# A change to a kernel

A Trainium2 kernel in raw Bass. Each change is traced through the code before it is run; then its result is given, and at the end why.

## The kernel

This version passes the check below. Parts that the changes do not touch are left out, as marked.

~~~python
import concourse.bass as bass
from concourse import mybir
from contextlib import ExitStack
F32 = mybir.dt.float32
F16 = mybir.dt.float16
U32 = mybir.dt.uint32
ALU = mybir.AluOpType
ACT = mybir.ActivationFunctionType
AXX = mybir.AxisListType.X
P = 128
XS = 16.0
WS = 256.0
EPS = 1e-5
LN_CHAIN = 6
class Count:
    def __init__(self, value=0):
        self.value = value
    def take(self, n=1):
        now = self.value
        self.value = now + n
        return now
# ... lines 22 to 25 left out
def layernorm_factors(pool, link, stats, work, cst, rs, nb, n):
# ... lines 27 to 32 left out
    pool.tensor_tensor(a, d, d, ALU.mult)
    pool.tensor_scalar(m2, m2, 1.0 / n, EPS, ALU.mult, ALU.add)
    link(pool.tensor_scalar(s, s, -0.5, None, ALU.mult))
    link(pool.tensor_tensor(a, a, quarter, ALU.mult))
    link(pool.tensor_tensor(v, a, m2, ALU.add))
# ... lines 38 to 43 stand in the diff
    names += [(n, g) for g in (-2, -1) for n in "qk"]
    def side(g):
        b, j = divmod(g, 4)
        tiles = (4 * (b + 1) + 2 * (j % 2), 4 * (b + 1) + 2 * (j % 2) + 1)
        if b == B - 1:
            return [], []
        return tuple([("x", t), ("c", t)] if j < 2 else [("v", t)] for t in tiles)
    for g in range(steps):
# ... lines 52 to 56 left out
        if b:
            names.append(("oT", g - 4))
        first, second = side(g)
        names += first
        if j == 1 and b >= 2:
            names.append(("ranks", b - 2))
# ... lines 63 to 74 stand in the diff
    E, _, R = wu.shape
    HD = 64
    KC = D // P
    TT = S // P
    K = 2
# ... lines 80 to 82 left out
    TILES = B * TT
    SC2 = XS * XS
    SHIFT = 44.0
    QS = 1.0 / WS
    UR = 2 * P
    ROWS = B * S
# ... lines 89 to 94 stand in the diff
    PASSES = ((0, 0), (0, 1), (1, 0))
    xt = x.rearrange("b (t p) d -> b t p d", p=P)
    ct = ctx_in.rearrange("b (t p) d -> b t p d", p=P)
    out_t = out.rearrange("b (t p) d -> (b t) p d", p=P)
    out_rows = out.rearrange("b s d -> (b s) d")
    table = nc.dram_tensor("expert_rows", (E * REGION + P, ROW // 2), U32, kind="Internal").ap()
    fw_dram = {n: nc.dram_tensor(f"f{n}_split", (P, 2, E, D), F16, kind="Internal").ap() for n in "uvo"}
    uses = bank_uses(B, TT)
    use = {name: k for k, name in enumerate(uses)}
    hi_uses = {name: k for k, name in enumerate(n for n in uses if n[0] in ("x", "c", "v", "q", "k", "oT"))}
    ctx = ExitStack()
    with ctx:
        sb = lambda name, shape, dt=F32: ctx.enter_context(nc.sbuf_tensor(name, shape, dt))
        ps = lambda name, shape, dt=F32: ctx.enter_context(nc.psum_tensor(name, shape, dt))
        sem = lambda name: ctx.enter_context(nc.semaphore(name))
# ... lines 110 to 120 left out
        xn = sb("xn", [P, 2, D])
# ... lines 122 to 130 left out
        O = [sb(f"O{r}", [P, TT, D]) for r in range(2)]
        oT = (sb("oT_hi", [P, KC, P], F16), sb("oT_lo", [P, KC, P], F16))
        second = sb("second_norm", [P, RING * ROW + 4 * D + 2 * D + 4 * D], F16)
        at = Count()
        take = lambda n: second[:, at.take(n):at.value]
# ... lines 136 to 176 left out
        pos_st = sb("pos_staged", [P, 2, TK], U32)
        base = sb("base", [P, E])
        out_rank = sb("outsider_rank", [P, 2, K, E])
        out_pos = sb("outsider_places", [P, K, E], U32)
# ... lines 181 to 201 stand in the diff
        xg_words = xg.rearrange("p r k c -> p (r k) c").bitcast(U32).rearrange("p (r k) c -> p r k c", k=K)
        xg_head = xg[:, :, :, 0:HEAD].rearrange("p r k c -> p (r k) c").bitcast(F32)
        uT = heads[:, XG * K * ROW:XG * K * ROW + 8 * D].rearrange("p (r a n) -> p r a n", r=2, a=2)
# ... lines 205 to 223 left out
        prefix_st = sem("zero_rows_stored")
# ... lines 225 to 235 left out
        evacuated = sem("general_bank_evacuated")
# ... lines 237 to 241 left out
        st_filled = sem("scores_filled")
# ... lines 243 to 250 left out
        x2_st = [sem(f"x2_stored{k}") for k in range(2)]
# ... lines 252 to 264 left out
        outsider_st = sem("outsider_numbers_stored")
        pos_ready = sem("places_ready")
        scattered = [[sem(f"rows_scattered{r}{h}") for h in range(2)] for r in range(2)]
        fw_ld = [sem(f"f_weights_loaded{k}") for k in range(3)]
        fw_hi = sem("f_weight_hi_written")
# ... lines 270 to 277 stand in the diff
        w_sel = sem("unit_scales_ready")
        ids_ready = sem("unit_row_numbers_ready")
# ... lines 280 to 283 left out
        added = [sem(f"results_added{r}") for r in range(2)]
        QK_DMAS = 12
        STEPS = B * 4
# ... lines 287 to 298 left out
        def _(sp):
# ... lines 300 to 302 left out
            def arrange(g):
                s, _ = slot_and_use(g + 2)
                for n, (one, two) in (("q", (Q1, Q2)), ("k", (K1, K2))):
                    sp.wait_ge(evacuated, use[n, g] + 1)
# ... lines 307 to 313 left out
            def max_rows(g):
                s, _ = slot_and_use(g)
# ... lines 316 to 319 left out
            def load_residual(n):
                k = n % 2
                since(sp, x2_st[k], n // 2 * 16)
                since(sp, xn2_ready, 2 * (n - 1))
                sp.dma_start(X2[:, k, :], xt[n // TT, n % TT]).then_inc(x2_ld[k], 16)
            def store_x2(n):
                k = n % 2
                sp.wait_ge(evacuated, use["out", n] + 1)
                sp.dma_start(out_t[n], X2[:, k, :]).then_inc(x2_st[k], 16)
            def turn(n):
                k = n % 2
                sp.wait_ge(row_split, n + 1)
                if n >= 2:
                    sp.wait_ge(filled, use["logits", n - 2] + 1)
                for a in range(2):
                    sp.dma_start_transpose(x2T[:, k, a], row_part(n, a)).then_inc(x2_turned[k], 16)
# ... lines 336 to 370 left out
            def step(b, j):
# ... lines 372 to 397 left out
                if g == STEPS - 6:
                    sp.wait_ge(filled, use["k", g - 1] + 1)
                    sp.wait_ge(filled, use["c", TILES - 1] + 1)
# ... lines 401 to 405 left out
                if g == STEPS - 2:
                    sp.wait_ge(filled, use["k", STEPS - 3] + 1)
                    load_split("o")
# ... lines 409 to 439 stand in the diff
            links, holds = Count(0), Count(0)
            def link(ins):
                ins.then_inc(pool_chain, 1)
                pool.wait_ge(pool_chain, links.take() + 1)
            def hold():
                since(pool, held, holds.value)
                nc.gpsimd.tensor_tensor(junk[:], C["ones32"][:, 0:1], C["ones32"][:, 0:1], ALU.mult).then_inc(held, 1)
                holds.take()
            def factors(b):
                pool.wait_ge(stats_ready, (b + 1) * TT)
                layernorm_factors(nc.gpsimd, link, stats, work, C["ln"], rs[:], nb[:], D).then_inc(ln_ready, 1)
            def factors2(n):
                k = n % 2
                pool.wait_ge(x2_stat, n + 1)
                v, y, r_, b_ = (ln2[:, k, i:i + 1] for i in range(4))
                link(nc.gpsimd.tensor_scalar(v, mv[:, k, 1:2], EPS, None, ALU.add))
                link(nc.gpsimd.tensor_tensor(y, v, C["ln"][:, 1, 0:1], ALU.pow))
                link(nc.gpsimd.tensor_scalar(r_, y, XS, None, ALU.mult))
                nc.gpsimd.tensor_scalar(b_, mv[:, k, 0:1], r_, -1.0, ALU.mult, ALU.mult).then_inc(ln2_ready, 1)
            def add_bias(n):
                k = n % 2
                pool.wait_ge(x2_ld[k], (n // 2 + 1) * 16)
                nc.gpsimd.tensor_tensor(X2[:, k, :], X2[:, k, :], tgbo[:], ALU.add).then_inc(xb_ready, 1)
            def row_lo(n):
                pool.wait_ge(xn2_ready, 2 * n + 2)
                nc.gpsimd.tensor_tensor(row_part(n, 1), xn2, row_part(n, 0), ALU.subtract).then_inc(row_split, 1)
            def scatter(w, h):
                pool.wait_ge(pos_ready, w + 1)
                hold()
                for t in (2 * h, 2 * h + 1):
                    for k in range(K):
                        c = t * K + k
                        nc.gpsimd.indirect_dma_start(table, bass.IndirectOffsetOnAxis(pos_st[:, w % 2, c:c + 1], 0),
                                                     row_words[:, (TT * w + t) % RING, :], None) \
                            .then_inc(scattered[w % 2][h], 16)
# ... lines 475 to 490 left out
            nc.gpsimd.tensor_scalar(tgbo[:], tgbo[:], gate[:, 1:2], None, ALU.mult).then_inc(tgbo_ready, 1)
            pool.wait_ge(tgbo_ready, 1)
            pool.wait_ge(prefix_st, 16)
            def step(b, j):
# ... lines 495 to 499 left out
                for hh in range(2):
                    hd = b * HB + 2 * j + hh
                    for c in (2, 3):
                        pool.wait_ge(ph_ready, hd * 4 + c + 1)
                        nc.gpsimd.tensor_tensor(Pl[:, hh, c, :], P32[:, c, :], Ph[:, hh, c, :],
                                                ALU.subtract).then_inc(pl_pool, 1)
# ... lines 506 to 512 left out
                if j == 3 and b < B - 2:
                    factors(b + 2)
# ... lines 515 to 546 stand in the diff
                return G[:, use[name] % 2, :]
            def hi_part(name, dst, scale):
                act.wait_ge(filled, use[name] + 1)
                src = bank(name)
                if dst.shape[-1] != S:
                    src = src.rearrange("p (c n) -> p c n", c=dst.shape[1])
                nc.scalar.activation(dst, src, ACT.Copy, scale=scale).then_inc(hi_done, 1)
# ... lines 554 to 560 left out
            def exps(hd, hh, *which):
                for c in which:
                    act.wait_ge(st_filled, hd * 4 + c + 1)
# ... lines 564 to 582 left out
            def project_hi(n, g):
                if g > -2:
                    s, turn = slot_and_use(g + 1)
                    act.wait_ge(qk_dma[s], turn * QK_DMAS * 16)
                hi_part((n, g), native[n][0][:], QS)
            def normalise2(n):
                k = n % 2
                act.wait_ge(ln2_ready, n + 1)
                since(act, row_split, n)
                factor = dict(scale=ln2[:, k, 2:3], bias=ln2[:, k, 3:4])
                nc.scalar.activation(xn2, X2[:, k, :], ACT.Identity, **factor).then_inc(xn2_ready, 1)
                if n >= RING:
                    act.wait_ge(*scatters_of(n - RING))
                nc.scalar.activation(row_part(n, 0), X2[:, k, :], ACT.Identity, **factor).then_inc(xn2_ready, 1)
            def gap_exp(w):
                act.wait_ge(gap_ready, w + 1)
                nc.scalar.activation(gexp[:], gap[:], ACT.Exp).then_inc(exp_ready, 1)
# ... lines 600 to 652 left out
                if more:
                    side(ahead + 1)
# ... lines 655 to 667 stand in the diff
            def results(s):
                r = s % 2
                act.wait_ge(w_sel, s + 1)
                since(act, added[r], (s // 2 - 1) * 2 * 16)
                for k in range(K):
                    act.wait_ge(y_filled, s * K + k + 1)
                    nc.scalar.activation(y_sb[:, s % YR, k, :], Y[r][k], ACT.Identity,
# ... lines 675 to 680 stand in the diff
                    unit_hi(s + 1)
                act.wait_ge(s_done, s + 1)
                since(act, y_filled, (s - 1) * K)
                nc.scalar.activation(sT[0][:, s % 2 * UR:(s % 2 + 1) * UR], s32, ACT.Copy).then_inc(s_hi, 1)
# ... lines 685 to 688 left out
        def _(dve):
            links = Count(0)
            def link(ins):
                ins.then_inc(chain, 1)
                dve.wait_ge(chain, links.take() + 1)
            def bank(name):
                return G[:, use[name] % 2, :]
            def lo_part(name, dst, hi_view, scale):
                dve.wait_ge(hi_done, hi_uses[name] + 1)
                src = bank(name)
                if dst.shape[-1] != S:
                    src = src.rearrange("p (c n) -> p c n", c=dst.shape[1])
                nc.vector.scalar_tensor_tensor(out=dst, in0=src, scalar=scale, in1=hi_view,
                                               op0=ALU.mult, op1=ALU.subtract).then_inc(evacuated, 1)
# ... lines 703 to 741 left out
            def x2_rows(n):
                k = n % 2
                dve.wait_ge(filled, use["out", n] + 1)
                dve.wait_ge(xb_ready, n + 1)
                nc.vector.scalar_tensor_tensor(out=X2[:, k, :], in0=bank(("out", n)), scalar=gate[:, 2:3],
                                               in1=X2[:, k, :], op0=ALU.mult, op1=ALU.add).then_inc(evacuated, 1)
                dve.wait_ge(evacuated, use["out", n] + 1)
                link(nc.vector.bn_stats(row_stats[:], X2[:, k, :]))
                since(dve, ln2_ready, n - 1)
                nc.vector.bn_aggr(mv[:, k, :], row_stats[:]).then_inc(x2_stat, 1)
# ... lines 752 to 762 left out
            def take_logits(n):
                dve.wait_ge(filled, use["logits", n] + 1)
                nc.vector.tensor_scalar(lg[:, n % TT, :], bank(("logits", n))[:, 0:E], 1.0 / (XS * WS), None,
                                        ALU.mult).then_inc(evacuated, 1)
            def best_two(w):
# ... lines 768 to 783 left out
            def take_ranks(w):
                dve.wait_ge(filled, use["ranks", w] + 1)
                nc.vector.tensor_copy(rk[:].rearrange("p t e -> p (t e)"), bank(("ranks", w))[:, 0:(TT + 1) * E]) \
                    .then_inc(evacuated, 1)
            def places(w):
                dve.wait_ge(exp_ready, w + 1)
                link(nc.vector.tensor_scalar(den[:], gexp[:], 1.0, None, ALU.add))
                first, other = (w12[:, :, k:k + 1].rearrange("p t o -> p (t o)") for k in range(K))
                link(nc.vector.reciprocal(first, den[:]))
                dve.wait_ge(evacuated, use["ranks", w] + 1)
# ... lines 794 to 806 left out
                if w >= 2:
                    for h in range(2):
                        dve.wait_ge(scattered[w % 2][h], w // 2 * 2 * K * 16)
                nc.vector.tensor_copy(pos_st[:, w % 2], pos_f[:]).then_inc(pos_ready, 1)
            def outsiders():
                number = C["tokid"][:, 0:K].unsqueeze(2).to_broadcast([P, K, E])
                spare_place = C["spare_place"][:].rearrange("p (t e) -> p t e", e=E)
                list_row = C["start"][:].unsqueeze(1).to_broadcast([P, K, E])
                before, good = out_rank[:, 0], out_rank[:, 1]
                nc.vector.tensor_copy(out_head[:, :, 0:1].rearrange("p t o -> p (t o)"), C["tokid"][:, 0:K])
                link(nc.vector.tensor_tensor(before, rk[:, 0:K, :], number, ALU.subtract))
                nc.vector.tensor_scalar(good, both[:, 0:K, :], 1.0, None, ALU.is_lt)
                link(nc.vector.tensor_tensor(before, before, list_row, ALU.add))
                link(nc.vector.tensor_scalar(before, before, -1.0, float(ROW // 8), ALU.add, ALU.mult))
# ... lines 821 to 873 stand in the diff
                turned_lo(n)
                weight_lo("qkvo"[n], n)
# ... lines 876 to 879 left out
            nc.vector.tensor_scalar(gate[:, 2:3], gate[:, 1:2], 1.0 / (XS * WS), None, ALU.mult).then_inc(gate_ready, 1)
            dve.wait_ge(tanh2_done, 1)
            nc.vector.tensor_scalar(gate2[:, 2:3], gate2[:, 1:2], 1.0 / (XS * WS), None, ALU.mult).then_inc(gate_ready, 1)
            nc.vector.tensor_copy(base[:], C["start"][:]).then_inc(gate_ready, 1)
# ... lines 884 to 886 left out
            nc.vector.scalar_tensor_tensor(out=Wg[1][:], in0=g_stage[:], scalar=WS, in1=Wg[0][:], op0=ALU.mult,
                                           op1=ALU.subtract).then_inc(gw_ready, 1)
# ... lines 889 to 899 left out
            dve.wait_ge(prefix_st, 16)
            def step(b, j):
# ... lines 902 to 955 left out
                    side(ahead + 1)
                if j == 1 and b >= 2:
# ... lines 958 to 977 stand in the diff
            def unit_weights(s):
# ... lines 979 to 995 stand in the diff
                if s < UNITS - 1:
                    unit_lo(s + 1)
                dve.wait_ge(a_done, s + 1)
                dve.wait_ge(v_filled, s + 1)
                nc.vector.scalar_tensor_tensor(out=s32, in0=th, scalar=XS * 0.5 / (XS * WS) ** 2,
                                               in1=Vp, op0=ALU.mult, op1=ALU.mult).then_inc(s_done, 1)
                dve.wait_ge(s_hi, s + 1)
                half = slice(s % 2 * UR, (s % 2 + 1) * UR)
                nc.vector.tensor_tensor(sT[1][:, half], s32, sT[0][:, half], ALU.subtract).then_inc(s_lo, 1)
                if s < UNITS - 1:
# ... lines 1006 to 1014 stand in the diff
                for n in range(n0, n1):
                    a, m = parts[n]
# ... lines 1017 to 1020 left out
            def transposes(name, src):
                g = bank(name)
                for c in range(KC):
                    last = nc.tensor.transpose(g[:, c * P:(c + 1) * P], src[:, c * P:(c + 1) * P], C["ident"][:])
                last.then_inc(filled, 1)
# ... lines 1026 to 1039 left out
            def row_max_scores(g, k):
                s, turn = slot_and_use(g)
# ... lines 1042 to 1080 left out
            def out_project(n):
                g = bank(("out", n))
                pe.wait_ge(evacuated, use["oT", n] + 1)
                product(g, split_parts(lambda a, c: oT[a][:, c, :],
                                       lambda m, c: W["o"][m][:, c, :])).then_inc(filled, 1)
            def logits(n):
                g = bank(("logits", n))
                k = n % 2
                pe.wait_ge(x2_turned[k], (n // 2 + 1) * 32)
                parts = [(x2T[:, k, a, c, :], Wg[m][:, c, :]) for c in range(KC) for a, m in PASSES + ((1, 1),)]
                product(g[:, 0:E], parts).then_inc(filled, 1)
            def ranks(w):
                g = bank(("ranks", w))
                pe.wait_ge(both_ready, w + 1)
                for t in range(TT + 1):
                    for k in range(min(t + 1, TT)):
                        last = nc.tensor.matmul(g[:, t * E:(t + 1) * E], C["tri"][:] if k == t else C["ones"][:],
                                                both[:, k, :], start=k == 0, stop=k == min(t, TT - 1))
                last.then_inc(filled, 1)
# ... lines 1100 to 1169 left out
            for b in range(B):
                for j in range(4):
                    step(b, j)
# ... lines 1173 to 1188 stand in the diff
                        for k in range(K):
                            last = nc.tensor.transpose(turned_f[a][:, c * UR + k * P:c * UR + (k + 1) * P],
                                                       xg[:, r, k, HEAD + a * D + c * P:HEAD + a * D + (c + 1) * P], C["ident16"][:])
                    last.then_inc(m_filled, 1)
            def up(n, dst, e, s, done):
# ... lines 1194 to 1198 left out
                last.then_inc(done, 1)
            def down(s, e):
                pe.wait_ge(s_lo, s + 1)
                r = s % 2
                for t in range(K):
                    since(pe, y_taken, (s - 2) * K + t + 1)
                    for a, m in PASSES:
                        w = FW["o"][m][:, bass.ds(e, 1), :].rearrange("p o n -> p (o n)")
                        last = nc.tensor.matmul(Y[r][t], sT[a][:, (r * K + t) * P:(r * K + t + 1) * P], w,
# ... lines 1208 to 1221 stand in the diff
                up("u", U, e, s, u_filled)
                if s < UNITS - 1:
                    unit_transposes(s + 1)
                since(pe, s_done, s)
                up("v", Vp, e, s, v_filled)
# ... lines 1227 to 1232 stand in the diff
def program(nc, x, ctx_1024, g_xattn, g_ffn, wq, wk, wv, wo, bo, gate_w, wu, wvf, wof, out):
    B, S, D = x.shape
    E = wu.shape[0]
    TT, UR, ROWS = S // P, 2 * P, B * S
    UNITS = ROWS * 2 // UR + E - 1
    with ExitStack() as ctx:
        sb = lambda name, shape, dt=F32: ctx.enter_context(nc.sbuf_tensor(name, shape, dt))
        written = ctx.enter_context(nc.semaphore("constants_written"))
        C = {"ident": sb("identity", [P, P]), "ident16": sb("identity16", [P, P], F16),
             "tri": sb("tri", [P, P], F16), "ones": sb("ones", [P, P], F16),
             "ones32": sb("ones32", [P, 1]), "ln": sb("ln_constants", [P, len(LN_CONSTANTS), TT]),
             "iota": sb("expert_numbers", [P, E]), "start": sb("list_starts", [P, E]),
             "thr": sb("block_starts", [P, ROWS // UR]), "unit_no": sb("unit_numbers", [P, UNITS]),
             "tokid": sb("token_numbers", [P, B * TT]), "row_no": sb("window_row_numbers", [P, 2]),
             "spare_place": sb("spare_places", [P, 2 * E]),
             "need": sb("adds_before", [P, UNITS + 1])}
        with nc.sbuf_tensor("wide_ones", [P, P], F32) as wide, nc.sbuf_tensor("above", [P, P], F32) as above, \
                nc.Block() as block:
            @block.vector
            def _(dve):
# ... lines 1253 to 1259 left out
            def _(pool):
                iota = lambda z, step, first, per_row: nc.gpsimd.iota(
# ... lines 1262 to 1283 left out
def kernel(**inputs):
# ... lines 1285 to 1290 left out
    for name in _INS:
        a = _np.ascontiguousarray(inputs[name])
        arrays[f"in_{name}_dram"] = a
        args.append(nc.dram_tensor(f"in_{name}_dram", a.shape, _mybir.dt.from_np(a.dtype), kind="ExternalInput").ap())
# ... lines 1295 to 1298 left out
~~~

## The check

Each version is built for the chip and then run in the instruction-level simulator with its race detector on. The run must end, and the outputs must be finite and agree with the reference within bounds. A version can fail by a data race, a semaphore race, a deadlock, NaN or inf, wrong values, a read of memory that it has not written, or a refusal by the build. The simulator fills memory that was never written with NaN and refuses most reads of bytes that still belong to an earlier tile. The race detector takes semaphore waits and drains, with what follows from them, as order. Queue order serves between TensorE's matmuls and transposes, except in the row-tile case below; on another engine it does not order a compute instruction's write after an earlier compute instruction's read, whatever the distance. It also counts as data races, when nothing orders them, two engines on one PSUM bank and 32-partition quadrant, reads included; two matmuls from different row tiles of one tiling mode into one bank and quadrant; and two Pool instructions in which different Q7 cores both read or both write the same 16 partitions, the cores being counted from each operand's start partition. A wait on an engine's compute instruction covers its earlier compute instructions. Most reads of SBUF or PSUM bytes last written under another tensor's name are refused, padding included.

## Change 1, to the kernel above

~~~diff
--- before.py
+++ after.py
@@ -38,6 +38,18 @@
     link(pool.tensor_tensor(y, v, neg_half, ALU.pow))
     link(pool.tensor_tensor(rs, y, scale, ALU.mult))
     return pool.tensor_tensor(nb, s, rs, ALU.mult)
+GAPS = 8
+def tail_uses(v, first):
+    names = []
+    if 1 <= v <= 4:
+        names.append(("out", first + v - 1))
+    if v <= 3:
+        names.append(("oT", first + v))
+    if v in (0, 1, 3, 4, 5, 6):
+        names.append(("logits", first - 2 + v if v < 2 else first - 3 + v))
+    if v in (2, 7):
+        names.append(("ranks", first // 4 - (v == 2)))
+    return names
 def bank_uses(B, TT):
     steps = 4 * B
     names = [(n, t) for t in range(TT) for n in "xc"] + [("v", t) for t in range(TT)]
@@ -63,12 +75,8 @@
         if b:
             names.append(("out", g - 4))
         names += second
-    for g in range(steps, steps + 6):
-        if g < steps + 4:
-            names += [("oT", g - 4), ("out", g - 4)]
-        names.append(("logits", g - 6))
-        if g % 4 == 1:
-            names.append(("ranks", g // 4 - 2))
+    for v in range(GAPS):
+        names += tail_uses(v, steps - 4)
     return names
 def layer(nc, x, ctx_in, g1, wq, wk, wv, wo, bo, g2, gate_w, wu, wvf, wof, out, C):
     B, S, D = x.shape
@@ -89,6 +97,9 @@
     REGION = UR + ROWS
     BE = ROWS // UR
     UNITS = ROWS * K // UR + E - 1
+    EARLY_BATCHES = B - 2
+    EARLY = -(-(EARLY_BATCHES * S * K - E * (UR - 1)) // UR)
+    LATE = UNITS - EARLY
     HEAD = 8
     ROW = HEAD + 2 * D
     RING, XG, YR = 6, 3, 4
@@ -181,21 +192,36 @@
         out_head = sb("outsider_heads", [P, K, 4])
         junk = sb("junk", [P, 1])
         nt = sb("nt", [P, 2, E])
-        cum = sb("cum", [P, 4, E])
+        cum = sb("cum", [P, 5, E])
         wsel = sb("unit_weights", [P, 4, K])
         wu_s = sb("unit_scales", [P, 2, K])
         spare_h = Ph[:].rearrange("p h t s -> p (h t s)").bitcast(F32)
         at = Count()
         take = lambda n: spare_h[:, at.take(n):at.value]
-        ue, unit_expert, unit_off, need = (take(UNITS) if k == 0 else take(UNITS).bitcast(U32) for k in range(4))
-        uw = take(7 * UNITS).rearrange("p (k u) -> p k u", k=7)
-        ids = take(K * UNITS).bitcast(U32).rearrange("p (u k) -> p u k", k=K)
-        valid = take(K * UNITS).rearrange("p (u k) -> p u k", k=K)
+        l_ue, l_expert, l_off, l_need = (take(LATE) if k == 0 else take(LATE).bitcast(U32) for k in range(4))
+        uw = take(8 * LATE).rearrange("p (k u) -> p k u", k=8)
+        l_ids = take(K * LATE).bitcast(U32).rearrange("p (u k) -> p u k", k=K)
+        valid = take(K * LATE).rearrange("p (u k) -> p u k", k=K)
+        spare_n = xn[:].rearrange("p k d -> p (k d)")
+        at = Count()
+        take = lambda n: spare_n[:, at.take(n):at.value]
+        e_ue, e_expert, e_off, e_need = (take(EARLY) if k == 0 else take(EARLY).bitcast(U32) for k in range(4))
+        e_uw = take(3 * EARLY).rearrange("p (k u) -> p k u", k=3)
+        e_ids = take(K * EARLY).bitcast(U32).rearrange("p (u k) -> p u k", k=K)
+        e_cmp = take(E * BE).rearrange("p (e b) -> p e b", e=E)
+        e_ucmp, e_ucmp2 = (take(EARLY * E).rearrange("p (u e) -> p u e", e=E) for _ in range(2))
+        e_cum = take(4 * E).rearrange("p (k e) -> p k e", k=4)
+        e_up_to = take(E)
+        used = take(E)
+        def listed(early, late, s):
+            return early[:, s:s + 1] if s < EARLY else late[:, s - EARLY:s - EARLY + 1]
+        def ids_of(s):
+            return e_ids[:, s, :] if s < EARLY else l_ids[:, s - EARLY, :]
         p32 = P32[:].rearrange("p t s -> p (t s)")
         cmp = p32[:, 0:E * BE].rearrange("p (e b) -> p e b", e=E)
-        ucmp = p32[:, E * BE:E * BE + UNITS * E].rearrange("p (u e) -> p u e", e=E)
-        ucmp2 = p32[:, E * BE + UNITS * E:E * BE + 2 * UNITS * E].rearrange("p (u e) -> p u e", e=E)
-        spare = p32[:, E * BE + 2 * UNITS * E:4 * S]
+        ucmp = p32[:, E * BE:E * BE + LATE * E].rearrange("p (u e) -> p u e", e=E)
+        ucmp2 = p32[:, E * BE + LATE * E:E * BE + 2 * LATE * E].rearrange("p (u e) -> p u e", e=E)
+        spare = p32[:, E * BE + 2 * LATE * E:4 * S]
         th, s32 = spare[:, 0:UR], spare[:, UR:2 * UR]
         sT = [spare[:, (2 + a) * UR:(3 + a) * UR].bitcast(F16) for a in range(2)]
         xg = heads[:, 0:XG * K * ROW].rearrange("p (r k c) -> p r k c", r=XG, k=K)
@@ -270,8 +296,8 @@
         fw_lo = sem("f_weight_lo_written")
         fw_st = [sem(f"f_weights_stored{k}") for k in range(3)]
         fw_back = {n: sem(f"f{n}_split_loaded") for n in "uvo"}
+        early_ready = sem("early_table_ready")
         table_ready = sem("unit_table_ready")
-        need_ready = sem("needed_adds_ready")
         rows_ld = [sem(f"unit_rows_loaded{r}") for r in range(XG)]
         m_filled = sem("unit_rows_turned")
         t_hi, t_lo = sem("unit_hi_written"), sem("unit_lo_written")
@@ -409,31 +435,45 @@
             for b in range(B):
                 for j in range(4):
                     step(b, j)
-            for g in range(STEPS, STEPS + 5):
-                if g < STEPS + 4:
-                    load_residual(g - 4)
-                turn(g - 5)
-                if g < STEPS + 4:
-                    store_x2(g - 4)
-            sp.wait_ge(table_ready, 2)
-            sp.wait_ge(outsider_st, E * K * 16)
-            sp.wait_ge(prefix_st, 16)
-            for r in range(2):
-                for h in range(2):
-                    sp.wait_ge(scattered[r][h], B // 2 * 2 * K * 16)
             def unit_rows(s):
                 r = s % XG
                 if s >= XG:
                     sp.wait_ge(m_filled, 2 * (s - XG) + 2)
                     sp.wait_ge(w_sel, s - XG + 1)
                     sp.wait_ge(ids_ready, s - XG + 1)
-                first = sp.value_load(unit_off[0:1, s:s + 1], min_val=0, max_val=E * REGION - UR)
+                first = sp.value_load(listed(e_off, l_off, s)[0:1], min_val=0, max_val=E * REGION - UR)
                 sp.dma_start(xg_words[:, r], table[bass.ds(first, UR), :].rearrange("(p k) c -> p k c", k=K)) \
                     .then_inc(rows_ld[r], 16)
+            def between(v):
+                n = TILES - TT + v
+                if 1 <= v < 4:
+                    load_residual(n)
+                if v == 0:
+                    turn(n - 1)
+                if 1 <= v <= 4:
+                    store_x2(n - 1)
+                if 2 <= v <= 5:
+                    turn(n - 2)
+            load_residual(TILES - TT)
+            sp.wait_ge(early_ready, 3)
+            sp.wait_ge(st_filled, STEPS * 8)
+            for r in range(2):
+                for h in range(2):
+                    sp.wait_ge(scattered[r][h], EARLY_BATCHES // 2 * 2 * K * 16)
+            for s in range(XG):
+                unit_rows(s)
             for s in range(UNITS):
-                unit_rows(s)
+                if s < GAPS:
+                    between(s)
+                if s + XG == EARLY:
+                    sp.wait_ge(table_ready, 3)
+                    sp.wait_ge(outsider_st, E * K * 16)
+                    for r in range(2):
+                        for h in range(2):
+                            sp.wait_ge(scattered[r][h], B // 2 * 2 * K * 16)
+                if s + XG < UNITS:
+                    unit_rows(s + XG)
             for r in range(2):
-                sp.wait_ge(x2_st[r], TILES // 2 * 16)
                 sp.wait_ge(added[r], (UNITS + 1 - r) // 2 * 2 * 16)
         @block.gpsimd
         def _(pool):
@@ -515,32 +555,45 @@
             for b in range(B):
                 for j in range(4):
                     step(b, j)
-            for g in range(STEPS, STEPS + 7):
-                if g < STEPS + 5:
-                    factors2(g - 5)
-                if g < STEPS + 4:
-                    add_bias(g - 4)
-                if g < STEPS + 5:
-                    row_lo(g - 5)
-                if g % 4 == 2:
-                    scatter(g // 4 - 2, 0)
-                    scatter(g // 4 - 2, 1)
-            for r in range(2):
-                pool.wait_ge(x2_st[r], TILES // 2 * 16)
-            pool.wait_ge(need_ready, 1)
-            def unit(s):
+            def between(v):
+                n = TILES - TT + v
+                if v == 0:
+                    factors2(n - 1)
+                if v < 4:
+                    add_bias(n)
+                if v == 0:
+                    row_lo(n - 1)
+                if 2 <= v <= 5:
+                    factors2(n - 2)
+                    row_lo(n - 2)
+                if v in (3, 8):
+                    scatter(B - 2 + v // 8, 0)
+                    scatter(B - 2 + v // 8, 1)
+            def unit_add(s):
                 pool.wait_ge(ids_ready, s + 1)
-                if s:
+                if s in (0, EARLY):
+                    for r in range(2):
+                        pool.wait_ge(x2_st[r], (EARLY_BATCHES * TT if s == 0 else TILES) // 2 * 16)
+                if s and (s < 3 or s == EARLY):
                     pool.wait_ge(added[(s - 1) % 2], ((s - 1) // 2 + 1) * 2 * 16)
+                elif s:
+                    wanted = pool.value_load(listed(e_need, l_need, s)[0:1], min_val=2 * 16, max_val=32 * UNITS)
+                    pool.wait_ge(added[(s - 1) % 2], wanted)
                 hold()
                 pool.wait_ge(y_taken, K * (s + 1))
                 since(pool, added[s % 2], s // 2 * 2 * 16)
                 for k in range(K):
-                    nc.gpsimd.indirect_dma_start(out_rows, bass.IndirectOffsetOnAxis(ids[:, s, k:k + 1], 0),
+                    nc.gpsimd.indirect_dma_start(out_rows, bass.IndirectOffsetOnAxis(ids_of(s)[:, k:k + 1], 0),
                                                  y_sb[:, s % YR, k, :], None, compute_op=ALU.add) \
                         .then_inc(added[s % 2], 16)
-            for s in range(UNITS):
-                unit(s)
+            pool.wait_ge(early_ready, 3)
+            for v in range(UNITS + 1):
+                if v <= GAPS:
+                    between(v)
+                if v == EARLY:
+                    pool.wait_ge(table_ready, 3)
+                if v:
+                    unit_add(v - 1)
         @block.scalar
         def _(act):
             def bank(name):
@@ -655,13 +708,16 @@
             for b in range(B):
                 for j in range(4):
                     step(b, j)
-            for g in range(STEPS, STEPS + 6):
-                if g < STEPS + 4:
-                    hi_part(("oT", g - 4), oT[0][:], 1.0)
-                if g < STEPS + 5:
-                    normalise2(g - 5)
-                if g % 4 == 1:
-                    gap_exp(g // 4 - 2)
+            def between(v):
+                n = TILES - TT + v
+                if v < 4:
+                    hi_part(("oT", n), oT[0][:], 1.0)
+                if v == 0:
+                    normalise2(n - 1)
+                if 2 <= v <= 5:
+                    normalise2(n - 2)
+                if v in (1, 6):
+                    gap_exp(B - 2 + v // 6)
             def unit_hi(s):
                 act.wait_ge(m_filled, 2 * s + 1)
                 nc.scalar.activation(uT[:, s % 2, 0, :], turned_f[0], ACT.Copy).then_inc(t_hi, 1)
@@ -675,6 +731,8 @@
                                          scale=wu_s[:, r, k:k + 1]).then_inc(y_taken, 1)
             unit_hi(0)
             for s in range(UNITS):
+                if s < GAPS:
+                    between(s)
                 act.wait_ge(u_filled, s + 1)
                 nc.scalar.activation(th, U, ACT.Tanh, scale=0.5 / (XS * WS)).then_inc(tanh_ready, 1)
                 if s < UNITS - 1:
@@ -821,53 +879,88 @@
                 link(nc.vector.tensor_tensor(before, before, spare_place, ALU.subtract))
                 link(nc.vector.tensor_tensor(before, before, good, ALU.mult))
                 nc.vector.tensor_tensor(out_pos[:], before, spare_place, ALU.add).then_inc(outsider_ready, 1)
+            def running_sum(z):
+                for k, d in enumerate((1, 2, 4)):
+                    nc.vector.tensor_copy(z[:, k + 1, 0:d], z[:, k, 0:d])
+                    link(nc.vector.tensor_tensor(z[:, k + 1, d:E], z[:, k, d:E], z[:, k, 0:E - d], ALU.add))
             def unit_table():
-                spread_e = lambda z: z.unsqueeze(1).to_broadcast([P, UNITS, E])
-                spread_u = lambda z: z.unsqueeze(2).to_broadcast([P, UNITS, E])
-                before, block_, limit, off, over, blocks, flag = (uw[:, k, :] for k in range(7))
+                spread_e = lambda z: z.unsqueeze(1).to_broadcast([P, LATE, E])
+                spread_u = lambda z: z.unsqueeze(2).to_broadcast([P, LATE, E])
+                number = C["unit_no"][:, 0:LATE]
+                first_, block_, limit, off, over, blocks, flag, done = (uw[:, k, :] for k in range(8))
                 link(nc.vector.tensor_tensor(nt[:, 0, :], base[:], C["start"][:], ALU.subtract))
                 nc.vector.tensor_scalar(nt[:, 1, :], nt[:, 0, :], float(-UR), None, ALU.add)
                 link(nc.vector.tensor_tensor(cmp, nt[:, 0, :].unsqueeze(2).to_broadcast([P, E, BE]),
                                              C["thr"][:].unsqueeze(1).to_broadcast([P, E, BE]), ALU.is_gt))
-                link(nc.vector.tensor_reduce(cum[:, 0, :], cmp, AXX, ALU.add))
-                for k, d in enumerate((1, 2, 4)):
-                    nc.vector.tensor_copy(cum[:, k + 1, 0:d], cum[:, k, 0:d])
-                    link(nc.vector.tensor_tensor(cum[:, k + 1, d:E], cum[:, k, d:E], cum[:, k, 0:E - d], ALU.add))
-                link(nc.vector.tensor_tensor(ucmp, spread_e(cum[:, 3, :]), spread_u(C["unit_no"][:]), ALU.is_le))
+                link(nc.vector.tensor_reduce(cum[:, 4, :], cmp, AXX, ALU.add))
+                link(nc.vector.tensor_tensor(cum[:, 0, :], cum[:, 4, :], used, ALU.subtract))
+                running_sum(cum)
+                link(nc.vector.tensor_tensor(ucmp, spread_e(cum[:, 3, :]), spread_u(number), ALU.is_le))
                 nc.vector.tensor_reduce(limit, ucmp, AXX, ALU.add)
                 link(nc.vector.tensor_tensor(ucmp2, ucmp, spread_e(cum[:, 0, :]), ALU.mult))
-                link(nc.vector.tensor_reduce(before, ucmp2, AXX, ALU.add))
-                nc.vector.tensor_scalar(ue, limit, float(E - 1), None, ALU.min)
-                link(nc.vector.tensor_tensor(block_, C["unit_no"][:], before, ALU.subtract))
-                nc.vector.tensor_copy(unit_expert, ue).then_inc(table_ready, 1)
-                nc.vector.tensor_tensor(over, limit, ue, ALU.subtract)
-                link(nc.vector.tensor_tensor(ucmp, spread_e(C["iota"][:]), spread_u(ue), ALU.is_equal))
+                link(nc.vector.tensor_reduce(first_, ucmp2, AXX, ALU.add))
+                nc.vector.tensor_scalar(l_ue, limit, float(E - 1), None, ALU.min)
+                link(nc.vector.tensor_tensor(block_, number, first_, ALU.subtract))
+                nc.vector.tensor_copy(l_expert, l_ue).then_inc(table_ready, 1)
+                nc.vector.tensor_tensor(over, limit, l_ue, ALU.subtract)
+                link(nc.vector.tensor_tensor(ucmp, spread_e(C["iota"][:]), spread_u(l_ue), ALU.is_equal))
                 nc.vector.tensor_scalar(flag, block_, 0.0, None, ALU.is_equal)
                 link(nc.vector.tensor_tensor(ucmp2, ucmp, spread_e(cum[:, 0, :]), ALU.mult))
                 link(nc.vector.tensor_reduce(blocks, ucmp2, AXX, ALU.add))
+                link(nc.vector.tensor_tensor(ucmp2, ucmp, spread_e(used), ALU.mult))
+                nc.vector.tensor_reduce(done, ucmp2, AXX, ALU.add)
+                link(nc.vector.tensor_tensor(blocks, blocks, flag, ALU.mult))
                 nc.vector.tensor_tensor(ucmp, ucmp, spread_e(nt[:, 1, :]), ALU.mult)
-                link(nc.vector.tensor_tensor(blocks, blocks, flag, ALU.mult))
+                link(nc.vector.tensor_tensor(block_, block_, blocks, ALU.add))
                 nc.vector.tensor_reduce(limit, ucmp, AXX, ALU.add)
-                link(nc.vector.tensor_tensor(block_, block_, blocks, ALU.add))
+                link(nc.vector.tensor_tensor(block_, block_, done, ALU.add))
                 link(nc.vector.tensor_scalar(block_, block_, -1.0, float(UR), ALU.add, ALU.mult))
                 link(nc.vector.tensor_tensor(limit, limit, block_, ALU.min))
-                link(nc.vector.scalar_tensor_tensor(out=off, in0=ue, scalar=float(REGION), in1=limit,
+                link(nc.vector.scalar_tensor_tensor(out=off, in0=l_ue, scalar=float(REGION), in1=limit,
                                                     op0=ALU.mult, op1=ALU.add))
-                nc.vector.tensor_scalar(unit_off, off, float(UR), None, ALU.add).then_inc(table_ready, 1)
+                nc.vector.tensor_scalar(l_off, off, float(UR), None, ALU.add).then_inc(table_ready, 1)
                 nc.vector.tensor_tensor(block_, block_, limit, ALU.subtract)
-                step_ = flag[:, 0:UNITS - 1]
-                link(nc.vector.tensor_tensor(step_, off[:, 1:UNITS], off[:, 0:UNITS - 1], ALU.subtract))
+                step_ = flag[:, 0:LATE - 1]
+                link(nc.vector.tensor_tensor(step_, off[:, 1:LATE], off[:, 0:LATE - 1], ALU.subtract))
                 link(nc.vector.scalar_tensor_tensor(out=block_, in0=over, scalar=float(ROWS), in1=block_,
                                                     op0=ALU.mult, op1=ALU.add))
-                nc.vector.tensor_tensor(valid, C["row_no"][:].unsqueeze(1).to_broadcast([P, UNITS, K]),
-                                        block_.unsqueeze(2).to_broadcast([P, UNITS, K]), ALU.is_ge)
-                link(nc.vector.tensor_tensor(before[:, 0:UNITS - 1], ue[:, 1:UNITS], ue[:, 0:UNITS - 1], ALU.not_equal))
-                link(nc.vector.tensor_scalar(blocks[:, 0:UNITS - 1], step_, float(-UR), None, ALU.is_gt))
-                link(nc.vector.scalar_tensor_tensor(out=step_, in0=step_, scalar=float(UR), in1=blocks[:, 0:UNITS - 1],
+                nc.vector.tensor_tensor(valid, C["row_no"][:].unsqueeze(1).to_broadcast([P, LATE, K]),
+                                        block_.unsqueeze(2).to_broadcast([P, LATE, K]), ALU.is_ge)
+                link(nc.vector.tensor_tensor(first_[:, 0:LATE - 1], l_ue[:, 1:LATE], l_ue[:, 0:LATE - 1], ALU.not_equal))
+                link(nc.vector.tensor_scalar(blocks[:, 0:LATE - 1], step_, float(-UR), None, ALU.is_gt))
+                link(nc.vector.scalar_tensor_tensor(out=step_, in0=step_, scalar=float(UR), in1=blocks[:, 0:LATE - 1],
                                                     op0=ALU.is_lt, op1=ALU.mult))
-                link(nc.vector.tensor_tensor(step_, step_, before[:, 0:UNITS - 1], ALU.max))
-                nc.vector.scalar_tensor_tensor(out=need[:, 1:UNITS], in0=step_, scalar=32.0, in1=C["need"][:, 0:UNITS - 1],
-                                               op0=ALU.mult, op1=ALU.add).then_inc(need_ready, 1)
+                link(nc.vector.tensor_tensor(step_, step_, first_[:, 0:LATE - 1], ALU.max))
+                nc.vector.scalar_tensor_tensor(out=l_need[:, 1:LATE], in0=step_, scalar=32.0,
+                                               in1=C["need"][:, EARLY:UNITS - 1],
+                                               op0=ALU.mult, op1=ALU.add).then_inc(table_ready, 1)
+            def early_table():
+                spread_e = lambda z: z.unsqueeze(1).to_broadcast([P, EARLY, E])
+                spread_u = lambda z: z.unsqueeze(2).to_broadcast([P, EARLY, E])
+                number = C["unit_no"][:, 0:EARLY]
+                first_, block_, other = (e_uw[:, k, :] for k in range(3))
+                link(nc.vector.tensor_tensor(nt[:, 0, :], base[:], C["start"][:], ALU.subtract))
+                link(nc.vector.tensor_scalar(nt[:, 0, :], nt[:, 0, :], float(-UR), None, ALU.add))
+                link(nc.vector.tensor_tensor(e_cmp, nt[:, 0, :].unsqueeze(2).to_broadcast([P, E, BE]),
+                                             C["thr"][:].unsqueeze(1).to_broadcast([P, E, BE]), ALU.is_ge))
+                link(nc.vector.tensor_reduce(e_cum[:, 0, :], e_cmp, AXX, ALU.add))
+                running_sum(e_cum)
+                nc.vector.tensor_scalar(e_up_to, e_cum[:, 3, :], float(EARLY), None, ALU.min)
+                link(nc.vector.tensor_tensor(e_ucmp, spread_e(e_cum[:, 3, :]), spread_u(number), ALU.is_le))
+                nc.vector.tensor_copy(used[:, 0:1], e_up_to[:, 0:1])
+                nc.vector.tensor_tensor(used[:, 1:E], e_up_to[:, 1:E], e_up_to[:, 0:E - 1], ALU.subtract)
+                nc.vector.tensor_reduce(e_ue, e_ucmp, AXX, ALU.add)
+                link(nc.vector.tensor_tensor(e_ucmp2, e_ucmp, spread_e(e_cum[:, 0, :]), ALU.mult))
+                link(nc.vector.tensor_reduce(first_, e_ucmp2, AXX, ALU.add))
+                nc.vector.tensor_copy(e_expert, e_ue).then_inc(early_ready, 1)
+                nc.vector.tensor_tensor(other[:, 0:EARLY - 1], e_ue[:, 1:EARLY], e_ue[:, 0:EARLY - 1], ALU.not_equal)
+                link(nc.vector.tensor_tensor(block_, number, first_, ALU.subtract))
+                link(nc.vector.tensor_scalar(block_, block_, 1.0, float(UR), ALU.add, ALU.mult))
+                nc.vector.scalar_tensor_tensor(out=e_off, in0=e_ue, scalar=float(REGION), in1=block_,
+                                               op0=ALU.mult, op1=ALU.add).then_inc(early_ready, 1)
+                nc.vector.scalar_tensor_tensor(out=e_need[:, 1:EARLY], in0=other[:, 0:EARLY - 1], scalar=32.0,
+                                               in1=C["need"][:, 0:EARLY - 1],
+                                               op0=ALU.mult, op1=ALU.add).then_inc(early_ready, 1)
             for n in range(TT):
                 statistics(n)
             for n in range(TT):
@@ -958,20 +1051,27 @@
                     places(b - 2)
                 if g == 9:
                     outsiders()
+                if g == STEPS - 2:
+                    early_table()
             for b in range(B):
                 for j in range(4):
                     step(b, j)
             head_out(B * HB - 1, (B - 1) % 2)
-            for g in range(STEPS, STEPS + 6):
-                if g < STEPS + 4:
-                    lo_part(("oT", g - 4), oT[1][:], oT[0][:], 1.0)
-                    x2_rows(g - 4)
-                take_logits(g - 6)
-                if g % 4 == 1:
-                    best_two(g // 4 - 2)
-                    take_ranks(g // 4 - 2)
-                    places(g // 4 - 2)
-            unit_table()
+            def between(v):
+                n = TILES - TT + v
+                if 1 <= v <= 4:
+                    x2_rows(n - 1)
+                if v < 4:
+                    lo_part(("oT", n), oT[1][:], oT[0][:], 1.0)
+                if v in (0, 1, 3, 4, 5, 6):
+                    take_logits(n - 2 if v < 2 else n - 3)
+                if v in (1, 6):
+                    best_two(B - 2 + v // 6)
+                if v in (2, 7):
+                    take_ranks(B - 2 + v // 7)
+                    places(B - 2 + v // 7)
+                if v == 7:
+                    unit_table()
             def unit_lo(s):
                 dve.wait_ge(m_filled, 2 * s + 2)
                 nc.vector.tensor_copy(uT[:, s % 2, 1, :], turned_f[1]).then_inc(t_lo, 1)
@@ -979,17 +1079,25 @@
                 r = s % XG
                 column = lambda i: xg_head[:, r * K:(r + 1) * K, i:i + 1].rearrange("p k o -> p (k o)")
                 dve.wait_ge(rows_ld[r], (s // XG + 1) * 16)
-                nc.vector.tensor_copy(ids[:, s, :], column(0)).then_inc(ids_ready, 1)
-                nc.vector.scalar_tensor_tensor(out=wsel[:, 0, :], in0=column(3), scalar=ue[:, s:s + 1], in1=column(1),
+                nc.vector.tensor_copy(ids_of(s), column(0)).then_inc(ids_ready, 1)
+                expert = listed(e_ue, l_ue, s)
+                nc.vector.scalar_tensor_tensor(out=wsel[:, 0, :], in0=column(3), scalar=expert, in1=column(1),
                                                op0=ALU.is_equal, op1=ALU.mult)
-                link(nc.vector.scalar_tensor_tensor(out=wsel[:, 1, :], in0=column(3), scalar=ue[:, s:s + 1], in1=column(2),
+                link(nc.vector.scalar_tensor_tensor(out=wsel[:, 1, :], in0=column(3), scalar=expert, in1=column(2),
                                                     op0=ALU.not_equal, op1=ALU.mult))
-                link(nc.vector.tensor_tensor(wsel[:, 2, :], wsel[:, 0, :], wsel[:, 1, :], ALU.add))
+                if s >= EARLY:
+                    link(nc.vector.tensor_tensor(wsel[:, 2, :], wsel[:, 0, :], wsel[:, 1, :], ALU.add))
                 since(dve, y_taken, (s - 1) * K)
-                nc.vector.tensor_tensor(wu_s[:, s % 2, :], wsel[:, 2, :], valid[:, s, :], ALU.mult).then_inc(w_sel, 1)
+                if s < EARLY:
+                    nc.vector.tensor_tensor(wu_s[:, s % 2, :], wsel[:, 0, :], wsel[:, 1, :], ALU.add).then_inc(w_sel, 1)
+                else:
+                    nc.vector.tensor_tensor(wu_s[:, s % 2, :], wsel[:, 2, :], valid[:, s - EARLY, :],
+                                            ALU.mult).then_inc(w_sel, 1)
             unit_lo(0)
             unit_weights(0)
             for s in range(UNITS):
+                if s < GAPS:
+                    between(s)
                 dve.wait_ge(tanh_ready, s + 1)
                 nc.vector.scalar_tensor_tensor(out=th, in0=th, scalar=1.0, in1=U,
                                                op0=ALU.add, op1=ALU.mult).then_inc(a_done, 1)
@@ -1006,9 +1114,12 @@
                     unit_weights(s + 1)
         @block.tensor
         def _(pe):
+            units_turned = Count(0)
             def bank(name):
                 u = use[name]
                 since(pe, evacuated, u - 1)
+                if units_turned.value:
+                    pe.wait_ge(t_lo if u % 2 else t_hi, units_turned.value)
                 return G[:, u % 2, :]
             def product(out_, parts, n0=0, n1=None):
                 n1 = len(parts) if n1 is None else n1
@@ -1173,16 +1284,23 @@
             for t in range(TT):
                 weighted(B * HB - 1, t)
             pe.wait_ge(o_ready, B * HB)
-            for g in range(STEPS, STEPS + 6):
-                if g < STEPS + 4:
-                    transposes(("oT", g - 4), O[(B - 1) % 2][:, g - STEPS, :])
-                    out_project(g - 4)
-                logits(g - 6)
-                if g % 4 == 1:
-                    ranks(g // 4 - 2)
+            def between(v):
+                for name in tail_uses(v, TILES - TT):
+                    what, n = name
+                    if what == "out":
+                        out_project(n)
+                    elif what == "oT":
+                        transposes(name, O[(B - 1) % 2][:, v, :])
+                    elif what == "logits":
+                        logits(n)
+                    else:
+                        ranks(n)
             def unit_transposes(s):
                 r = s % XG
+                units_turned.take()
                 pe.wait_ge(rows_ld[r], (s // XG + 1) * 16)
+                pe.wait_ge(evacuated, use["oT", TILES - TT] if s == 0 else 1 + max(
+                    use[name] for v in range(min(s, GAPS)) for name in tail_uses(v, TILES - TT)))
                 for a, taken in ((0, t_hi), (1, t_lo)):
                     since(pe, taken, s)
                     for c in range(KC):
@@ -1208,14 +1326,15 @@
                                                 start=(a, m) == PASSES[0], stop=(a, m) == PASSES[-1])
                     last.then_inc(y_filled, 1)
             def expert_of(s):
-                return pe.value_load(unit_expert[0:1, s:s + 1], min_val=0, max_val=E - 1)
-            pe.wait_ge(table_ready, 1)
-            pe.wait_ge(evacuated, len(uses))
+                return pe.value_load(listed(e_expert, l_expert, s)[0:1], min_val=0, max_val=E - 1)
+            pe.wait_ge(early_ready, 1)
             unit_transposes(0)
             for n in "uvo":
                 pe.wait_ge(fw_back[n], 16)
             e = expert_of(0)
             for s in range(UNITS):
+                if s < GAPS:
+                    between(s)
                 pe.wait_ge(t_hi, s + 1)
                 pe.wait_ge(t_lo, s + 1)
                 since(pe, a_done, s)
@@ -1227,6 +1346,8 @@
                 if s:
                     down(s - 1, e_before)
                 e_before = e
+                if s == EARLY - 1:
+                    pe.wait_ge(table_ready, 1)
                 if s < UNITS - 1:
                     e = expert_of(s + 1)
             down(UNITS - 1, e_before)
~~~

### Trace

1. Diff inventory.
- `tail_uses`/`bank_uses`: new order of G bank uses over 8 gaps.
- `EARLY`, `LATE`: the unit table is split in two.
- Buffers: `cum` grows to 5; late tables sit in `Ph`/`P32`, early ones in `xn`; adds `listed` and `ids_of`.
- Semaphores: `early_ready` added, `need_ready` removed.
- SP: `unit_rows` runs three ahead, `between(v)` is interleaved, waits are split in two, and the final x2_st wait is gone.
- Pool: `between(v)`, then `unit_add(v-1)`, with a loaded wait value.
- ACT: `between` before each unit's tanh.
- DVE: `early_table` at g == STEPS-2, a rewritten `unit_table`, `between`, and a weights branch.
- PE: `units_turned` in `bank`, evacuated waits in `unit_transposes`, `between`, and split table waits.

2. Sizes. B is not printed. `E` is 8, from shifts 1, 2, 4. `TT` is taken as 4 from `g % 4`. Trying B = 8 and S = 512 gives UNITS = 32+7 = 39, EARLY = ceil((6144-2040)/256) = 17 and LATE = 22. With D = 512, `xn` holds 1024 words. The early carve takes 68+51+34+128+272+32+16 = 601, so it fits. In `P32`, 128+352 leaves 1568 of 2048 words, and `sT` ends at 1024. `l_need[:, 1:22]` pairs with `C["need"][:, 17:38]`, 21 elements each.

3. Do early offsets match late ones? Early is `(block+1)*UR + e*REGION`. Late is `(block-1)*UR`, then `+UR` in `l_off`, with block 0 raised by `blocks` and everything by `done`. For the k-th remaining block, k ≥ 1, data block done+k-1 results, and the first late unit takes the last block. The early blocks 0..done-1 are thus not repeated. `base` at g = 30 includes `places(5)`, done at g = 29 (b = 7, `b - 2`), which is six windows = EARLY_BATCHES. The arithmetic agrees.

4. Can SP's wait for scattered ≥ 192 be met by window 6's increments? `places` waits `scattered[w % 2][h], w // 2 * 2 * K * 16` = 192 for w = 6 before `pos_ready`, and the scatter waits for that. Window 4 is complete first, so the wait is unambiguous.

5. G bank order. TILES = 32, first = 28. v=0: oT28, logits26. v=1: out28, oT29, logits27. v=2: out29, oT30, ranks6. v=3: out30, oT31, logits28. v=4: out31, logits29. v=5: logits30. v=6: logits31. v=7: ranks7. DVE's `between` evacuates in this same order: `x2_rows`, `lo_part`, then logits or ranks. `unit_transposes(1)` waits for everything of v = 0 to be evacuated, and `bank` waits on t_hi or t_lo. If `turned_f[0]` and `turned_f[1]` are G's two banks (that line is left out), this guards both directions.

6. Prologue of the tail. SP's `load_residual(28)` waits xn2_ready ≥ 54. The old tail began with `normalise2(27)` at g = STEPS, so the steps reach 26, that is 54 increments. SP loads units 0 to 2 after early_ready 3, which DVE raises at g = 30. PE turns unit 0, then `unit_hi(0)` and `unit_lo(0)` run. Nothing here needs the gaps.

7. Gap 0. Pool: `factors2(27)`, `add_bias(28)`, `row_lo(27)`. ACT: oT28 hi, `normalise2(27)`, so xn2_ready = 56. SP: `turn(27)`. All of them are met: x2_stat 28 comes from the steps, because the old tail began with `x2_rows(28)`.

8. Gap 1. SP: `load_residual(29)` needs xn2_ready ≥ 2*28 = 56, met by gap 0. Pool: only `add_bias(29)`; `if v == 0` and `2 <= v <= 5` both exclude factors. DVE's `x2_rows(28)` needs xb_ready 29, raised by Pool in gap 0, and it raises x2_stat to 29. SP then does `store_x2(28)`. Pool's `unit_add(0)` needs y_taken 2, which comes from ACT's `results(0)`, behind PE's `down(0)`, in unit 1; that needs nothing later from Pool. It proceeds.

9. Gap 2, Pool. The text order is `if v < 4: add_bias(n)` with n = 30, then `if 2 <= v <= 5: factors2(n - 2)`, that is `factors2(28)`. Can `add_bias(30)` start? It waits `x2_ld[k], (n // 2 + 1) * 16` = x2_ld[0] ≥ 256, which is met only by SP's `load_residual(30)`.

10. SP's `load_residual(30)` in gap 2 first has `since(sp, x2_st[0], 15*16)`, met by the store of tile 28. Next is `since(sp, xn2_ready, 2 * (n - 1))` = 58. Who raises xn2_ready to 58? Each `normalise2` adds 2, so tiles 0..27 give 56 and `normalise2(28)` gives 57 and 58. ACT issues it in gap 2 and starts it with `act.wait_ge(ln2_ready, n + 1)` = 29.

11. ln2_ready is raised once per `factors2`; `factors2(27)` made it 28. The 29th is `factors2(28)`, which stands behind `add_bias(30)` on Pool's in-order queue. So Pool waits for x2_ld, SP waits for xn2_ready, ACT waits for ln2_ready, and ln2_ready waits for Pool. That is a closed cycle.

12. Could another path open it? The body of `since` is left out, but its uses wait for the given positive value, and the need is real: tiles 28 and 30 share `X2[:, 0]`. The prior tail ran `factors2(g-5)` before `add_bias(g-4)`, so at tile 30 it had already done factors2 for tile 29. The new order delays tile 28's factors to gap 2 and puts them second. The cycle holds whatever B is, since n = TILES-2 always needs factors of TILES-4. No other printed code increments ln2_ready, x2_ld or xn2_ready for these tiles.

13. Remaining places. The loaded `wanted` waits let units of one expert overlap, where list rows are distinct; a change of expert or overlapping offsets adds 32. At s = EARLY the full wait stands. x2 stores of tiles 24 to 31 touch rows outside the first six batches, so early adds do not meet them. Dropping SP's final x2_st wait is covered by Pool's `TILES // 2 * 16` wait before unit EARLY's adds. New PE waits sit in program order with no further cycle up to gap 1. Each new operand is in SBUF or is an existing PSUM read by DVE or ACT, so no build refusal is seen.

14. Weighing. The cycle in gap 2 is met on every schedule, early in the tail. No race was found before it. The forecast is that the run stops with Pool at `add_bias(TILES-2)`, SP at its residual load and ACT at `normalise2(TILES-4)`.

Verdict before the run: it deadlocks (chance of passing: 3 in 100).

### Result

The version deadlocked.

~~~text
DeadlockException: Deadlock detected!
simulate(): machine quiescent with 13 timeline(s) still parked — deadlock:
  Core 0: ACT waits for PL, PL waits for SP, SP waits for ACT.
  Core 0: ACT is stuck at I-5581 (EventSemaphore, just before kernel.py:646): ln2_factors_ready (Sem156) is 28 and must be >= 29. PL I-2731 (TensorScalarPtr, kernel.py:498) would add 1, but comes 4 instructions after I-2723, where PL is stuck; 3 more instructions would add to it.
  Core 0: PL is stuck at I-2723 (TensorTensor, kernel.py:502): residual_loaded0 (Sem150) is 240 and must be >= 256. SP I-1109 (DMACopy, kernel.py:350) would add 16, but SP is stuck at it.
  Core 0: SP is stuck at I-1109 (DMACopy, kernel.py:350):
~~~

## Trying a fix

Steps 9 to 11 found it: Pool at 502 is `add_bias(30)` with `residual_loaded0` 240 of 256, and ACT lacks `ln2_factors_ready` 29. The printed SP line is cut. `factors2(n - 2)` must precede `add_bias(n)`; gap 3 has the same slip, mended too.

~~~diff
--- before.py
+++ after.py
@@ -560,4 +560,6 @@
                 if v == 0:
                     factors2(n - 1)
+                if 2 <= v <= 5:
+                    factors2(n - 2)
                 if v < 4:
                     add_bias(n)
@@ -565,5 +567,4 @@
                     row_lo(n - 1)
                 if 2 <= v <= 5:
-                    factors2(n - 2)
                     row_lo(n - 2)
                 if v in (3, 8):
~~~

`factors2(28)` needs only `x2_stat` 29 from gap 1, so ACT can raise `xn2_ready` to 58, SP can load tile 30 and `add_bias(30)` can start. Gap 3 follows likewise for tiles 29 and 31. No count or buffer changes. The later gaps' waits trace through, including both scatters. The risk is a fault hidden so far: the reuse of `xn`, the split table or the loaded waits in `unit_add`, partly resting on left-out lines. Chance of passing: 77 in 100.

The patched version passed the check.

The run confirms that the new order opens the cycle and that no second fault shows in this check; it was not run on a chip. The patch cures the fault: `factors2(n - 2)` only moves up, no wait is added, and the change keeps all its parts. Gap 3 is mended by the same lines and was not tested alone. The forecast's doubt about `xn` and the loaded waits partly rested on left-out lines.

## Why change 1 failed

The deciding rule is in the code: on an in-order queue, a wait must not stand ahead of the instruction that its own fulfilment needs. Before the change, each turn of the tail put `factors2` of the previous tile before `add_bias`. The Trainium skill's hang page lists an unsatisfiable set of semaphore waits as a cause of hangs. A chip would therefore hang too, though that is not run.

The trace in hindsight. The forecast was right, and by the true cause. Steps 9 to 11 decided it, and their counts recount correctly. Step 2 guessed B = 8 and TT = 4; the message's 256 fits TILES = 32. Step 3 placed `places(5)` at g = 29, and the printed `if j == 1 and b >= 2:` bears that out for B = 8. Step 5 rested on the unseen `turned_f`, and step 12 on the unseen body of `since`; the message's link from SP to ACT supports the latter. The patched version's pass supports steps 3, 4 and 13 for this test. The trace named no second fault, and none showed.

To carry over. When a software-pipelined tail is re-spaced into gaps, follow one tile around all its engines and check, on each in-order queue, that a wait for a later tile's buffer does not precede the work on the earlier tile that frees that buffer.
